# A change to a kernel

A Trainium2 kernel in raw Bass. Each change is traced through the code before it is run; then its result is given, and at the end why.

## The inputs

The reference program's inputs, by name, type and shape:

~~~text
x: float32 [4, 1024, 256]
ctx_1024: float32 [4, 77, 256]
mask_BxS2_ik1: int32 [4, 77]
g_xattn: float32 [2]
g_ffn: float32 [2]
L0_ffn_gate_w: float32 [8, 256]
L0_ffn_gate_b: float32 [8]
L0_ffn_w1: float32 [8, 256, 256]
L0_ffn_b1: float32 [8, 256]
L0_ffn_w3: float32 [8, 256, 256]
L0_ffn_b3: float32 [8, 256]
L0_ffn_w2: float32 [8, 256, 256]
L0_ffn_b2: float32 [8, 256]
L0_ffn_ws1: float32 [512, 256]
L0_ffn_bs1: float32 [512]
L0_ffn_ws3: float32 [512, 256]
L0_ffn_bs3: float32 [512]
L0_ffn_ws2: float32 [256, 512]
L0_ffn_bs2: float32 [256]
L1_xattn_Wq: float32 [256, 16]
L1_xattn_bq: float32 [16]
L1_xattn_Wk: float32 [256, 16]
L1_xattn_bk: float32 [16]
L1_xattn_Wv: float32 [256, 16]
L1_xattn_bv: float32 [16]
L1_xattn_Wo: float32 [256, 256]
L1_xattn_bo: float32 [256]
L1_ffn_w_gate: int32 [768, 256]
L1_ffn_w_up: int32 [768, 256]
L1_ffn_w_down: int32 [256, 768]
~~~

## The kernel

This version passes the check below. Parts that the changes do not touch are left out, as marked.

~~~python
from contextlib import ExitStack
import concourse.bass as bass
from concourse import mybir
B, S, D, KV = 4, 1024, 256, 77
NE, F = 8, 256
SF, LF = 512, 768
DH, NH = 16, 16
P = 128
KD = D // P
T = B * S
GT = 4
NG = T // (P * GT)
# ... lines 13 to 41 left out
def flamingo_kernel(nc, i, out):
    ctx = ExitStack()
    with ctx:
        sems = {}
        def sem(name):
            if name not in sems:
                sems[name] = ctx.enter_context(nc.semaphore(name))
            return sems[name]
# ... lines 50 to 130 left out
        xin, xinr = zip(*(w1.put_turned(f"xin{p}", [P, GT, D]) for p in range(2)))
# ... lines 132 to 254 left out
        bank = ctx.enter_context(nc.psum_tensor("bank", [P, 8, 512], F32))
# ... lines 256 to 286 left out
        def above_zero(n):
            return not isinstance(n, int) or n > 0
# ... lines 289 to 299 left out
        def _(sp):
            def small(dst, src, name="small_in"):
                sp.dma_start(dst, src).then_inc(sem(name), 16)
            def load_x(g, p):
                if above_zero(GT * (g - 1)):
                    sp.wait_ge(sem("x1_done"), GT * (g - 1))
# ... lines 306 to 311 left out
            def store_mid(f, p):
                sp.wait_ge(sem("x1_done"), GT * (f + 1))
                sp.wait_ge(sem("shared_done"), pairs(f + 1))
                sp.dma_start(rows(xmid, f), x1[p]).then_inc(sem(f"mid_out{p}"), 16)
            def store_late(f):
                sp.wait_ge(sem("n2Tl_done"), KD * (f + 1))
# ... lines 318 to 431 left out
            for u in range(NU):
# ... lines 433 to 438 left out
                if u == 6:
                    sp.wait_ge(sem("t2_done"), halves(NG - 1))
                    sp.wait_ge(sem("x1_done"), GT * NG)
# ... lines 442 to 482 left out
        def _(pool):
# ... lines 484 to 507 left out
            def rstd_first(g):
# ... lines 509 to 512 left out
                if g >= 2:
                    pool.wait_ge(sem("probs_done"), GT * (g - 1))
# ... lines 515 to 535 left out
            def scatter(f, p, ks=(0, 1), tiles=range(GT)):
                pool.wait_ge(sem("pos_done"), f + 1)
                for k in ks:
# ... lines 539 to 638 left out
                pool.wait_ge(sem("filled"), 4)
                pool.memset(attnT[96:97, :, :], 1.0).then_inc(sem("filled"), 1)
                pool.wait_ge(sem("filled"), 5)
            pool.wait_ge(sem("y_mm_done"), NU)
            pool.wait_ge(sem("y_done"), NU)
            for s in range(3):
                pool.wait_ge(sem(f"tile_out{s}"), 16 * len(range(s, NU, 3)))
            def paced(b, c, j, m):
                pool.wait_ge(sem("g3_done"), m)
                gather(b, c, range(j, j + 1))
            def after_up(v, m, j):
                pool.wait_ge(sem("u_done"), MS * (NG + v) + m + 1)
                gather(0, 1, range(j, j + 1))
            gather(0, 0, range(GT))
            pool.wait_ge(sem("d_done"), pairs(NG) + 2)
            gather(0, 1, range(0, 1))
            after_up(1, 0, 1)
            after_up(1, 1, 2)
            rstd3(0, 0, "n3_done")
            after_up(1, 2, 3)
            gather(1, 0, range(0, 1))
            pool.wait_ge(sem("t3_done"), KD)
            gather(1, 0, range(1, 2))
            pool.wait_ge(sem("d_done"), pairs(NG) + 4)
            rstd3(0, 1, "n3_done")
            gather(1, 0, range(2, 3))
            pool.wait_ge(sem("u_done"), MS * (NG + 2) + 1)
            gather(1, 0, range(3, 4))
            fill_attn()
            gather(1, 1, range(0, 1))
            pool.wait_ge(sem("u_done"), MS * (NG + 2) + 2)
            gather(1, 1, range(1, 2))
            pool.wait_ge(sem("s3_done"), GB)
            gather(1, 1, range(2, 3))
            pool.wait_ge(sem("u_done"), MS * (NG + 2) + 3)
            gather(1, 1, range(3, 4))
            rstd3(1, 0, "n4_done")
            rstd3(0, 2, "n3_done")
            rstd3(1, 1, "n4_done")
            gather(2, 0, range(0, 3))
            rstd3(0, 3, "n3_done")
            paced(2, 0, 3, 1)
            paced(2, 1, 0, 3)
            rstd3(0, 4, "n3_done")
            paced(2, 1, 1, 6)
            paced(2, 1, 2, 7)
            rstd3(1, 2, "n4_done")
            paced(2, 1, 3, 9)
            paced(3, 0, 0, 10)
            rstd3(1, 3, "n4_done")
            paced(3, 0, 1, 11)
            paced(3, 0, 2, 12)
            paced(3, 0, 3, 13)
            rstd3(0, 5, "n3_done")
            paced(3, 1, 0, 15)
            paced(3, 1, 1, 16)
            rstd3(1, 4, "n4_done")
            paced(3, 1, 2, 18)
            paced(3, 1, 3, 20)
            rstd3(1, 5, "n4_done")
            rstd3(0, 6, "n3_done")
            rstd3(0, 7, "n3_done")
            rstd3(1, 6, "n4_done")
            rstd3(1, 7, "n4_done")
        @block.scalar
        def _(act):
            def copy(dst, src):
                return act.activation(dst, src, ACT.Copy)
            def stage_high(c, dst, n):
                act.wait_ge(sem(f"stage_in{c}"), 16 * n)
                copy(dst, stage[c]).then_inc(sem(f"high_done{c}"), 1)
            def expert_high(g):
                if g >= 6:
                    act.wait_ge(sem("setup_copied"), 8)
                    act.wait_ge(sem("l1_out"), 64)
                stage_high(g % 3, w2h[:, g, :], g // 3 + 3)
            def ln2_apply(g, p, tiles=range(GT)):
                if g >= 2:
                    act.wait_ge(sem(f"scattered{p}"), g // 2 * (2 * GT * 16))
                act.wait_ge(sem("shift1"), halves(g) if g else tiles[-1] // 2 + 1)
# ... lines 719 to 725 stand in the diff
                    copy(n1T[:, k, :], bank[:, banks[k], :]).then_inc(sem("n1T_done"), 1)
            def t1_copy_half(h):
                act.wait_ge(sem("t1_done"), h + 1)
                copy(n1T[:, :, 2 * h * P:(2 * h + 2) * P], bank[:, 4 + h, :].rearrange("p (k n) -> p k n", k=KD))\
                    .then_inc(sem("n1T_done"), 1)
            def softmax(g, tiles=range(GT)):
                act.wait_ge(sem("negmax_done"), 2 * halves(g))
                act.wait_ge(sem("pt_done"), halves(g - 1))
                act.wait_ge(sem("pscale_done"), 2 * halves(g - 1))
                for j in tiles:
                    act.activation(probs[:, j, :], bank[:, 6, j * P:j * P + KV], ACT.Exp, bias=negmax[:, j:j + 1],
                                   scale=rstd1[g % 2][:, j:j + 1], accum_out=psums[:, j:j + 1]).then_inc(sem("probs_done"), 1)
            def softmax_half(h):
                act.wait_ge(sem("negmax_done"), 2 * h + 2)
                for j in range(2 * h, 2 * h + 2):
                    act.activation(probs[:, j, :], bank[:, 6 - 4 * h, (j % 2) * P:(j % 2) * P + KV], ACT.Exp,
                                   bias=negmax[:, j:j + 1], scale=rstd1[0][:, j:j + 1],
                                   accum_out=psums[:, j:j + 1]).then_inc(sem("probs_done"), 1)
            def pt_copy(g):
                act.wait_ge(sem("pv_done"), GT * g)
                act.wait_ge(sem("pt_done"), halves(g))
                copy(probsT, bank[0:KV, 7, :]).then_inc(sem("probsT_done"), 1)
            def pt_copy_half(h):
                act.wait_ge(sem("pt_done"), h + 1)
                copy(probsT[:, 2 * h * P:(2 * h + 2) * P], bank[0:KV, 2 if h else 7, 0:2 * P]).then_inc(sem("probsT_done"), 1)
            def silu(f, m):
                act.wait_ge(sem("u_done"), MS * f + m + 1)
                if above_zero(MS * f + m - 1):
                    act.wait_ge(sem("hl_done"), MS * f + m - 1)
                n = slice(0, now(f) * P)
                act.activation(sil[m % 2][:, n], up_bank(f, m)[0], ACT.Silu, bias=bs13[:, 0, m:m + 1])\
                    .then_inc(sem("silu_done"), 1)
            def hidden_high(f, m):
                act.wait_ge(sem("h_done"), MS * f + m + 1)
                if above_zero(f):
                    act.wait_ge(sem("d_done"), pairs(f))
                n = slice(0, now(f) * P)
                copy(hh[:, m, n], sil[m % 2][:, n]).then_inc(sem("hh_done"), 1)
            def t2_copy(g, ks=range(KD)):
                act.wait_ge(sem("t2_done"), halves(g))
                act.wait_ge(sem("n2T_out"), 32 * min(g, HALVED))
                for k in ks:
                    copy(n2Th[:, k, :], bank[:, 4 + k, :]).then_inc(sem("n2Th_done"), 1)
            def t2_copy_half(h):
                act.wait_ge(sem("t2_done"), h + 1)
                copy(n2Th[:, :, 2 * h * P:(2 * h + 2) * P], bank[:, 4 + 2 * h, :].rearrange("p (k n) -> p k n", k=KD))\
                    .then_inc(sem("n2Th_done"), 1)
            def logit_copy(f):
                if above_zero(f):
                    act.wait_ge(sem("gate_done"), f)
                act.wait_ge(sem("gateT_done"), f + 1)
                copy(logitT, bank[0:2 * NE, 7, :]).then_inc(sem("logitT_done"), 1)
            def route_exp(f):
                act.wait_ge(sem("dlog_done"), f + 1)
                act.activation(elog, dlog, ACT.Exp).then_inc(sem("elog_done"), 1)
            def keys_copy():
                act.wait_ge(sem("setup_mm"), 1)
                act.activation(kT.rearrange("j b s -> j (b s)"), bank[0:DH, 2, 0:B * KV], ACT.Identity, bias=bqk[:, 1:2])\
                    .then_inc(sem("setup_copied"), 1)
                act.activation(vT.rearrange("j b s -> j (b s)"), bank[:, 7, 0:B * KV], ACT.Identity, bias=bvr)\
                    .then_inc(sem("setup_copied"), 1)
            def queries_copy():
                act.wait_ge(sem("setup_mm"), 2)
                for m in range(KD):
                    copy(kq0[:, m, :, :].rearrange("p b s -> p (b s)"), bank[:, piece_bank(2, m), 0:B * KV])\
                        .then_inc(sem("setup_copied"), 1)
                copy(kb0, bank[0:KV, piece_bank(2, 1), 400:400 + B]).then_inc(sem("setup_copied"), 1)
            def outs_copy(h):
                act.wait_ge(sem("setup_mm"), 3 + h)
                act.wait_ge(sem("filled"), 3)
                copy(vo0[0:KV, 2 * h:2 * h + 2, :].rearrange("p b d -> p (b d)"), bank[0:KV, piece_bank(3 + h, 0), :])\
                    .then_inc(sem("setup_copied"), 1)
            def biases_copy():
                act.wait_ge(sem("setup_mm"), 5)
                copy(b13c.rearrange("p m e -> p (m e)"), bank[:, piece_bank(5, 0), 0:4 * NE]).then_inc(sem("setup_copied"), 1)
            def step(g, p, nxt=True):
# ... lines 802 to 824 stand in the diff
                ln2_apply(g, p, second)
                hidden_high(f, 3)
                if g == 1:
                    expert_high(0)
                route_exp(f)
                t2_copy(g, (0,))
                t2_copy(g, (1,))
                if nxt:
                    softmax(g + 1, first)
# ... lines 834 to 839 stand in the diff
                             (bs13.rearrange("p a m -> p (a m)"), i["bs13"]), (bs2f, i["bs2"].partition_broadcast(3))):
                act.dma_start(dst, src).then_inc(sem("small_in"), 16)
            t1_copy_half(0)
            t1_copy_half(1)
            for c in range(2):
                stage_high(c, wsh[:, c, :], 1)
            stage_high(2, wsh[:, 2, :], 1)
            act.wait_ge(sem("small_in"), 16 * 6)
            act.activation(gains, gains_raw, ACT.Tanh).then_inc(sem("gains_done"), 1)
            softmax_half(0)
            softmax_half(1)
            pt_copy_half(0)
            t1_copy(1, (0, 3))
            pt_copy_half(1)
            for c in range(3):
                stage_high(c, wsh[:, 3 + c, :], 2)
            ln2_apply(0, 0, range(2))
            t2_copy_half(0)
            keys_copy()
            softmax(1)
            ln2_apply(0, 0, range(2, GT))
            pt_copy(1)
            t2_copy_half(1)
            for g in range(1, NG):
                step(g, g % 2, nxt=(g + 1 < NG))
            f = NG - 1
            def weights_high(u):
                act.wait_ge(sem(f"stage_in{u % 3}"), 16 * (EARLY[u % 3] + u // 3 + 1))
                if u >= 2:
                    act.wait_ge(sem("hm_done"), u - 1)
                copy(wph[u % 2], wraw[u % 3]).then_inc(sem("high_done0"), 1)
            logit_copy(f)
            silu(f, 0)
            hidden_high(f, 0)
            silu(f, 1)
            hidden_high(f, 1)
            silu(f, 2)
            hidden_high(f, 2)
            silu(f, 3)
            route_exp(f)
            hidden_high(f, 3)
            weights_high(0)
            def rows_high(u):
                n = KD * (P2 if pair(u) else P)
                act.wait_ge(sem("tx_done"), u + 1)
                copy(xTh[u % 2][:, 0:n], bank[:, 4 + u % 2, 0:n]).then_inc(sem("xTh_done"), 1)
            def silu_of(u):
                if pair(u):
                    at = tile_slot(u)
                    e = act.value_load(tile_expert[0:1, at:at + 1], min_val=0, max_val=NE - 1)
                    act.wait_ge(sem("ha_done"), at + 1)
                    if u >= 2:
                        act.wait_ge(sem("hTl_done"), u - 1)
                    for m in range(2):
                        n = slice(m * P2, (m + 1) * P2)
                        act.activation(hb[u % 2][:, n], bank[:, 2 * (u % 2), n], ACT.Silu,
                                       bias=b13c[:, m:m + 1, bass.ds(e, 1)].rearrange("p m e -> p (m e)"))\
                            .then_inc(sem("silu2_done"), 1)
                else:
                    act.wait_ge(sem("hb_done"), tile_slot(u) - NP + 1)
                    act.activation(hb[u % 2][:, 0:F], hb[u % 2][:, 0:F], ACT.Silu).then_inc(sem("silu2_done"), 1)
            def high_of(u):
                if u >= 2:
                    act.wait_ge(sem("y_mm_done"), u - 1)
                if pair(u):
                    act.wait_ge(sem("h2_done"), 2 * (tile_slot(u) + 1))
                    copy(hTh[u % 2], hb[u % 2]).then_inc(sem("hTh_done"), 1)
                else:
                    act.wait_ge(sem("th_done"), tile_slot(u) - NP + 1)
                    copy(hTh[u % 2][:, 0:KD * P], bank[:, 6 + u % 2, KD * P:2 * KD * P]).then_inc(sem("hTh_done"), 1)
            def out_copy(u):
                n = D * (2 if pair(u) else 1)
                if u >= 3:
                    act.wait_ge(sem(f"tile_out{u % 3}"), 16 * (u // 3))
                act.wait_ge(sem("y_mm_done"), u + 1)
                copy(yg[u % 3].rearrange("p j d -> p (j d)")[:, 0:n], bank[:, 6 + u % 2, 0:n]).then_inc(sem("y_done"), 1)
            act.wait_ge(sem("table_done"), 3)
            rows_high(0)
            weights_high(1)
            rows_high(1)
# ... lines 920 to 946 left out
            def copy_n3(u, ks=range(KD)):
                if u >= GB:
                    act.wait_ge(sem("s3_done"), u - 1)
                for k in ks:
# ... lines 951 to 961 left out
            def copy_n4(u, ks=range(KD)):
# ... lines 963 to 967 left out
                for k in ks:
# ... lines 969 to 1028 left out
            norm4(0, first)
            norm4(0, second)
            copy_n4(0, (0,))
            copy_n4(0, (1,))
            for b in range(B):
                nxt = b + 1 < B
                u = (b + 1) * GB
                if b == 0:
                    norm4(1, first)
                if b == 0:
                    norm4(1, second)
                silu3(b, 0, 0)
                if nxt:
                    norm3(u, first)
                if b == 0:
                    copy_n4(1, (0,))
                high3(b, 0, 0)
                if b == 0:
                    copy_n4(1, (1,))
                silu3(b, 0, 1)
                if nxt:
                    norm3(u, second)
                silu3(b, 0, 2)
                high3(b, 0, 1)
                if nxt:
                    copy_n3(u, (0,))
                if nxt:
                    copy_n3(u, (1,))
                silu3(b, 0, 3)
                high3(b, 0, 2)
                if nxt:
                    norm3(u + 1, first)
                if nxt:
                    norm3(u + 1, second)
                silu3(b, 0, 4)
                high3(b, 0, 3)
                if nxt:
                    copy_n3(u + 1, (0,))
                if nxt:
                    copy_n3(u + 1, (1,))
                high3(b, 0, 4)
                silu3(b, 0, 5)
                high3(b, 0, 5)
                if nxt:
                    softmax3(b + 1)
                silu3(b, 1, 0)
                silu3(b, 1, 1)
                high3(b, 1, 0)
                silu3(b, 1, 2)
                high3(b, 1, 1)
                high3(b, 1, 2)
                silu3(b, 1, 3)
                if nxt:
                    norm4(u, first)
                high3(b, 1, 3)
                if nxt:
                    norm4(u, second)
                silu3(b, 1, 4)
                high3(b, 1, 4)
                silu3(b, 1, 5)
                if nxt:
                    copy_n4(u, (0,))
                high3(b, 1, 5)
                if nxt:
                    norm4(u + 1, first)
                if nxt:
                    copy_n4(u, (1,))
                if nxt:
                    norm4(u + 1, second)
                if nxt:
                    copy_n4(u + 1, (0,))
                if nxt:
                    copy_n4(u + 1, (1,))
        @block.tensor
        def _(pe):
            mm = pe.matmul
            def turn(out, rows):
                return pe.transpose(out.bitcast(F32R), rows, identr)
            def keep_warm(n, b=1):
                for _ in range(n):
# ... lines 1109 to 1121 stand in the diff
                if g:
                    pe.wait_ge(sem("probs_done"), GT * g)
                for j in range(GT):
                    o = bank[:, 6, j * P:j * P + KV]
                    for k in range(KD):
                        mm(o, n1T[:, k, j * P:(j + 1) * P], ctxC[:, k, b, :], start=(k == 0), stop=False)
                    last = mm(o, onesb, barred[:, b, :], start=False, stop=True)
                last.then_inc(sem("s_done"), 1)
            def probs_t(g):
                pe.wait_ge(sem("probs_done"), GT * (g + 1))
                if g >= 2:
                    pe.wait_ge(sem("rrow_done"), g - 1)
                else:
                    pe.wait_ge(sem("setup_copied"), 2)
                for j in range(GT):
                    last = turn(bank[0:KV, 7, j * P:(j + 1) * P], probsr[:, j, :])
                last.then_inc(sem("pt_done"), 1)
            def values(g, b, tiles=range(GT)):
                pe.wait_ge(sem("probsT_done"), halves(g))
                pe.wait_ge(sem("n2Tl_done"), KD * g if g > 1 else 1)
# ... lines 1142 to 1150 stand in the diff
                        last = turn(bank[:, 4 + k, j * P:(j + 1) * P], n2r[p][:, j, k * P:(k + 1) * P])
                last.then_inc(sem("t2_done"), 1)
            def three(o, ah, al, bh, bl, first, final):
                mm(o, ah, bh, start=first, stop=False)
                mm(o, ah, bl, start=False, stop=False)
                return mm(o, al, bh, start=False, stop=final)
            def high_first(f):
                return () if f == 0 else (0, 1) if f < HALVED else (0,)
            def high_rows_first(f, n):
                ms = high_first(f)
                if 1 in ms:
                    pe.wait_ge(sem("h_done"), MS * f)
                for k in range(KD):
                    pe.wait_ge(sem("n2Th_done"), KD * f + k + 1)
                    for m in ms:
                        s, o = slice(m * P, (m + 1) * P), up_bank(f, m)[0]
                        mm(o, wsh[:, k, s], n2Th[:, k, n], start=(k == 0), stop=False)
                        mm(o, wsl[:, k, s], n2Th[:, k, n], start=False, stop=False)
                for k in range(KD):
                    pe.wait_ge(sem("n2Tl_done"), KD * f + k + 1)
                    for m in ms:
                        s, o = slice(m * P, (m + 1) * P), up_bank(f, m)[0]
                        mm(o, wsh[:, k, s], n2Tl[:, k, n], start=False, stop=(k == KD - 1))
            def up(f, m, between=None):
                if f == 0 and m == 0:
                    pe.wait_ge(sem("n2Tl_done"), 1)
                    pe.wait_ge(sem("n2Th_done"), 1)
                if f == 0 and m == 3:
                    pe.wait_ge(sem("ctx_centred"), 1 + KD)
                if m == 2 and f <= 5:
                    pe.wait_ge(sem("setup_copied"), (2, 2, 5, 6, 7, 8)[f])
                if f < HALVED:
                    if f and m < 2:
                        pe.wait_ge(sem("h_done"), MS * (f - 1) + m + 3)
                    elif f:
                        pe.wait_ge(sem("shared_done"), pairs(f))
                elif f == HALVED and m == 0:
                    pe.wait_ge(sem("h_done"), MS * f)
                elif m < 2:
                    pe.wait_ge(sem("shared_done"), pairs(f) if m else pairs(f - 1) + 1)
                else:
                    pe.wait_ge(sem("h_done"), MS * f + m - 1)
                n = slice(0, now(f) * P)
                for w, o in enumerate(up_bank(f, m)):
                    if w == 0 and m in high_first(f):
                        if m == 0:
                            high_rows_first(f, n)
                        if between:
                            between()
                        continue
                    for k in range(KD):
                        c = KD * w + k
                        s = slice(m * P, (m + 1) * P)
                        last = three(o, wsh[:, c, s], wsl[:, c, s], n2Th[:, k, n], n2Tl[:, k, n], k == 0, k == KD - 1)
                    if w == 0 and between:
                        between()
                last.then_inc(sem("u_done"), 1)
            def down_parts(tiles, lo, hi):
                halves = (tiles[0:2], tiles[2:])
                if lo:
                    return [(j, k) for j in tiles for k in range(lo, hi)]
                return [(j, k) for half in halves for k in range(lo, hi) for j in half]
            def down(f, lo, hi, high=None, low=None, tiles=None, base=0):
                high, low = hh if high is None else high, hl if low is None else low
                tiles = range(now(f)) if tiles is None else tiles
                if lo == 0:
                    if f == 0:
                        pe.wait_ge(sem("low_done1"), 2)
                        pe.wait_ge(sem("low_done2"), 2)
                        pe.wait_ge(sem("bias_ready"), 2)
                    pe.wait_ge(sem("h_done"), MS * f + (2 if f < HALVED else MS - 1))
                waited = lo
                places = [bank[:, base + j if f >= NG else down_bank(f, j), 0:D] for j in range(GT)]
                for j, k in down_parts(tiles, lo, hi):
                    if (j, k) == (2, 0):
                        pe.wait_ge(sem("h_done"), MS * f + MS)
                    if k == 0 and j % 2 == 0:
                        for both in (j, j + 1):
                            mm(places[both], ones3, bs2, start=True, stop=False)
                    if k >= waited:
                        pe.wait_ge(sem("hh_done"), MS * f + k + 1)
                        pe.wait_ge(sem("hl_done"), MS * f + k + 1)
                        waited = k + 1
                    c, s = 4 + k // 2, slice((k % 2) * D, (k % 2 + 1) * D)
                    t = slice(j * P, (j + 1) * P)
                    last = three(places[j], high[:, k, t], low[:, k, t], wsh[:, c, s], wsl[:, c, s], False, k == MS - 1)
                    if k == MS - 1 and j % 2:
                        last.then_inc(sem("d_done"), 1)
            def gate(g):
                if g == 0:
                    pe.wait_ge(sem("bias_ready"), 1)
                pe.wait_ge(sem("n2Tl_done"), KD * (g + 1))
                pe.wait_ge(sem("n2Th_done"), KD * (g + 1))
                pe.wait_ge(sem("probsT_done"), min(halves(g + 1), halves(NG - 1)))
                if above_zero(g):
                    pe.wait_ge(sem("rrow_done"), g)
                for k in range(KD):
                    mm(bank[0:2 * NE, 7, :], gw[:, k, :], n2Th[:, k, :], start=(k == 0), stop=False)
                    last = mm(bank[0:2 * NE, 7, :], gw[:, k, :], n2Tl[:, k, :], start=False, stop=(k == KD - 1))
                last.then_inc(sem("gateT_done"), 1)
            def gate_back(f):
                pe.wait_ge(sem("logitT_done"), f + 1)
                for j in range(GT):
                    last = pe.transpose(bank[:, 7, 2 * j * NE:2 * (j + 1) * NE], logitT[:, j * P:(j + 1) * P], ident[0:2 * NE, 0:2 * NE])
                last.then_inc(sem("gate_done"), 1)
            def rank(f):
                pe.wait_ge(sem("routed_done"), f + 1)
                pe.wait_ge(sem("base_done"), f + 1)
                o = bank[:, 7, 0:GT * NE].rearrange("p (j e) -> p j e", j=GT)
                mm(o, tri, routed, start=True, stop=False)
                for j in range(GT - 1):
                    mm(o[:, j + 1:GT, :], onesb, routed[:, j:j + 1, :].broadcast_to([P, GT - 1 - j, NE]),
                       start=False, stop=False, skip_group_check=True)
                mm(o, onesb, rank_base.unsqueeze(1).broadcast_to([P, GT, NE]), start=False, stop=True).then_inc(sem("rank_done"), 1)
            def keys():
                pe.wait_ge(sem("l1_in"), 16 * 7)
                for k in range(KD):
                    mm(bank[0:DH, 2, 0:B * KV], wk[:, k, :], ctxT[:, :, k, :], start=(k == 0), stop=(k == KD - 1))
                for k in range(KD):
                    last = mm(bank[:, 7, 0:B * KV], wv[:, k, :], ctxT[:, :, k, :], start=(k == 0), stop=(k == KD - 1))
                last.then_inc(sem("setup_mm"), 1)
            def queries():
                pe.wait_ge(sem("setup_copied"), 2)
                pe.wait_ge(sem("shared_done"), pairs(2))
                for m in range(KD):
                    mm(bank[:, piece_bank(2, m), 0:B * KV], wqT[:, m * P:(m + 1) * P], kT.rearrange("j b s -> j (b s)"), start=True, stop=True)
                for b in range(B):
                    last = mm(bank[0:KV, piece_bank(2, 1), 400 + b:401 + b], kT[:, b, :], bqk[:, 0:1], start=True, stop=True)
                last.then_inc(sem("setup_mm"), 1)
            def outs(h):
                pe.wait_ge(sem("bias_ready"), 3)
                pe.wait_ge(sem("shared_done"), pairs(3 + h))
                for b in (2 * h, 2 * h + 1):
                    o = bank[0:KV, piece_bank(3 + h, 0), (b % 2) * D:(b % 2 + 1) * D]
                    last = mm(o, vT[:, b, :], wo[:, 0, :], start=True, stop=True)
                last.then_inc(sem("setup_mm"), 1)
            def biases():
                pe.wait_ge(sem("l1_in"), 16 * 7)
                pe.wait_ge(sem("shared_done"), pairs(5))
                for m in range(4):
                    last = pe.transpose(bank[:, piece_bank(5, 0), m * NE:(m + 1) * NE], b13r[:, m * P:(m + 1) * P], ident[0:NE, 0:NE])
                last.then_inc(sem("setup_mm"), 1)
            def step(g, b, bn, p, nxt=True):
                f = g - 1
# ... lines 1295 to 1300 stand in the diff
                    outs(g - 4)
                if g == 6:
                    biases()
                up(f, 1)
                if g == 1:
                    probs_t(1)
                if g == 1:
                    t2_half(1)
# ... lines 1309 to 1326 stand in the diff
            def t1_half(h):
                if h:
                    pe.wait_ge(sem("x_half"), 16)
                else:
                    pe.wait_ge(sem("x_in0"), 16)
                for k in range(KD):
                    for j in range(2):
                        last = turn(bank[:, 4 + h, (2 * k + j) * P:(2 * k + j + 1) * P], xinr[0][:, 2 * h + j, k * P:(k + 1) * P])
                last.then_inc(sem("t1_done"), 1)
            def scores_half(h):
                pe.wait_ge(sem("n1T_done"), h + 1)
                for j in range(2):
                    o, t = bank[:, 6 - 4 * h, j * P:j * P + KV], 2 * h + j
                    for k in range(KD):
                        mm(o, n1T[:, k, t * P:(t + 1) * P], ctxC[:, k, 0, :], start=(k == 0), stop=False)
                    if h == 0 and j == 0:
                        pe.wait_ge(sem("mask_ready"), 1)
                    last = mm(o, onesb, barred[:, 0, :], start=False, stop=True)
                last.then_inc(sem("s_done"), 1)
            def probs_t_half(h):
                pe.wait_ge(sem("probs_done"), 2 * h + 2)
                for j in range(2):
                    last = turn(bank[0:KV, 2 if h else 7, j * P:(j + 1) * P], probsr[:, 2 * h + j, :])
                last.then_inc(sem("pt_done"), 1)
            def values_half(h):
                pe.wait_ge(sem("probsT_done"), h + 1)
                for j in range(2):
                    mm(bank[:, 4 + h, j * D:(j + 1) * D], probsT[:, (2 * h + j) * P:(2 * h + j + 1) * P], ctxr[:, 0, :],
                       start=True, stop=True).then_inc(sem("pv_done"), 1)
            def t2_half(h):
                pe.wait_ge(sem("n2_done"), 2 * h + 2)
                if h:
                    pe.wait_ge(sem("probs_done"), 2 * GT)
                else:
                    pe.wait_ge(sem("x1_done"), 2)
                for k in range(KD):
                    for j in range(2):
                        last = turn(bank[:, 4 + 2 * h, (2 * k + j) * P:(2 * k + j + 1) * P], n2r[0][:, 2 * h + j, k * P:(k + 1) * P])
                last.then_inc(sem("t2_done"), 1)
            def t1_second():
                pe.wait_ge(sem("x_in1"), 16)
                for k, at in enumerate((0, 3)):
                    for j in range(GT):
                        last = turn(bank[:, at, j * P:(j + 1) * P], xinr[1][:, j, k * P:(k + 1) * P])
                    last.then_inc(sem("t1_done"), 1)
            pe.wait_ge(sem("pool_const"), 3)
            keep_warm(6)
            t1_half(0)
            pe.wait_ge(sem("ctx_in"), 16)
            pe.wait_ge(sem("pool_const"), 6)
            for k in range(KD):
                last = mm(bank[:, 6, 0:KV], mean_of, ctxT[:, 0, k, :], start=(k == 0), stop=(k == KD - 1))
            last.then_inc(sem("ctx_mean"), 1)
            t1_half(1)
            keep_warm(1)
            pe.wait_ge(sem("ctx_centred"), 1)
            scores_half(0)
            scores_half(1)
            keep_warm(4)
            pe.wait_ge(sem("ctxr_in"), 32)
            pe.wait_ge(sem("pool_const"), 18)
            probs_t_half(0)
            keep_warm(2)
            t1_second()
            values_half(0)
            probs_t_half(1)
            values_half(1)
            keep_warm(1)
            scores(1, 0)
            pe.wait_ge(sem("ctx_rest"), 48)
            pe.wait_ge(sem("n1T_done"), KD * 2)
            for k in range(KD):
                last = mm(bank[:, 3, 0:(B - 1) * KV], mean_of, ctxT[:, 1:B, k, :], start=(k == 0), stop=(k == KD - 1))
            last.then_inc(sem("ctx_mean"), 1)
            t2_half(0)
            keys()
            for c in range(3):
                pe.wait_ge(sem(f"low_done{c}"), 1 if c else 2)
            for g in range(1, NG):
                step(g, g // GB, min(g + 1, NG - 1) // GB, g % 2, nxt=(g + 1 < NG))
# ... lines 1407 to 1439 left out
            pe.wait_ge(sem("n2Tl_done"), KD * NG)
# ... lines 1441 to 1443 left out
            pe.wait_ge(sem("n2Tl_done"), KD * NG)
            keep_warm(8, 4)
            pe.wait_ge(sem("shared_done"), pairs(NG))
            def tx(u):
# ... lines 1448 to 1451 left out
                for k in range(KD):
                    for j in range(tiles):
                        at = (tiles * k + j) * P
                        last = turn(bank[:, 4 + u % 2, at:at + P], xgr[u % 4][:, j, k * P:(k + 1) * P])
# ... lines 1456 to 1482 left out
            def th(u):
# ... lines 1484 to 1486 left out
                for k in range(KD):
                    last = turn(bank[:, 6 + p, (KD + k) * P:(KD + k + 1) * P], hbr[p][:, k * P:(k + 1) * P])
# ... lines 1489 to 1540 left out
            def t3(u, ks=range(KD)):
# ... lines 1542 to 1546 left out
                for k in ks:
                    for j in range(GT):
                        last = turn(bank[:, 4 + 2 * (u % GB) + k, j * P:(j + 1) * P], n3r[:, u % GB, j, k * P:(k + 1) * P])
# ... lines 1550 to 1568 left out
            def t4(u):
# ... lines 1570 to 1572 left out
                for k in range(KD):
                    for j in range(GT):
                        last = turn(bank[:, base + k, j * P:(j + 1) * P], n4r[:, j, k * P:(k + 1) * P])
# ... lines 1576 to 1685 left out
        def _(dve):
# ... lines 1687 to 1723 left out
            def row_max(g):
                dve.wait_ge(sem("s_done"), halves(g))
                dve.wait_ge(sem("probs_done"), GT * g)
# ... lines 1727 to 1739 left out
            def prob_scale(g):
                dve.wait_ge(sem("probs_done"), GT * (g + 1))
# ... lines 1742 to 1744 left out
            def prob_scale_half(h):
                n = slice(2 * h, 2 * h + 2)
                dve.wait_ge(sem("probs_done"), 2 * h + 2)
# ... lines 1748 to 1750 left out
            def residual_half(h):
                dve.wait_ge(sem("pscale_done"), 2 * h + 2)
                dve.wait_ge(sem("pv_done"), 2 * h + 2)
                for j in range(2 * h, 2 * h + 2):
                    stt(x1[0][:, j, :], bank[:, 4 + h, (j % 2) * D:(j % 2 + 1) * D], pscale[:, j:j + 1], xin[0][:, j, :],
                        ALU.mult, ALU.add).then_inc(sem("x1_done"), 1)
            def ln2_stats_half(h):
                n = slice(2 * h, 2 * h + 2)
                for j in range(2 * h, 2 * h + 2):
                    dve.wait_ge(sem("x1_done"), j + 1)
# ... lines 1761 to 1768 left out
            def t2_low_half(h):
                dve.wait_ge(sem("n2Th_done"), h + 1)
                n = slice(2 * h * P, (2 * h + 2) * P)
                tt(n2Tl[:, :, n], bank[:, 4 + 2 * h, :].rearrange("p (k n) -> p k n", k=KD), n2Th[:, :, n], ALU.subtract)\
                    .then_inc(sem("n2Tl_done"), 1)
            def residual1(g, p, turns, tiles=range(GT)):
                dve.wait_ge(sem("pscale_done"), 2 * halves(g))
                if above_zero(turns * 16):
                    dve.wait_ge(sem(f"mid_out{p}"), turns * 16)
                for j in tiles:
                    dve.wait_ge(sem("pv_done"), GT * g + (j // 2 + 1) * 2)
                    stt(x1[p][:, j, :], bank[:, 4 + j // 2, (j % 2) * D:(j % 2 + 1) * D], pscale[:, j:j + 1], xin[p][:, j, :],
                        ALU.mult, ALU.add).then_inc(sem("x1_done"), 1)
            def ln2_stats(g, p, tiles=range(GT)):
                for j in tiles:
                    dve.wait_ge(sem("x1_done"), GT * g + j + 1)
# ... lines 1785 to 1788 left out
            def t2_low(g, ks=range(KD)):
                for k in ks:
                    dve.wait_ge(sem("n2Th_done"), KD * g + k + 1)
                    tt(n2Tl[:, k, :], bank[:, 4 + k, :], n2Th[:, k, :], ALU.subtract).then_inc(sem("n2Tl_done"), 1)
# ... lines 1793 to 1850 left out
            def route_d2(f, p, turns):
# ... lines 1852 to 1857 left out
                if above_zero(turns * (2 * GT * 16)):
# ... lines 1859 to 2088 left out
            def x2(u, ks=(0, 1), tiles=range(GT)):
                b, c = u // GB, u % GB
                if ks[0] == 0 and tiles[0] == 0:
# ... lines 2092 to 2095 left out
                for k in ks:
# ... lines 2097 to 2156 left out
            def n4_low(u, ks=range(KD)):
                base = 6 - 2 * (u % GB)
                for k in ks:
# ... lines 2160 to 2419 left out
~~~

## The check

Each version is built for the chip and then run in the instruction-level simulator with its race detector on. The run must end, and the outputs must be finite and agree with the reference within bounds. A version can fail by a data race, a semaphore race, a deadlock, NaN or inf, wrong values, a read of memory that it has not written, or a refusal by the build. The simulator fills memory that was never written with NaN and refuses most reads of bytes that still belong to an earlier tile. The race detector takes semaphore waits and drains, with what follows from them, as order. Queue order serves between TensorE's matmuls and transposes, except in the row-tile case below; on another engine it does not order a compute instruction's write after an earlier compute instruction's read, whatever the distance. It also counts as data races, when nothing orders them, two engines on one PSUM bank and 32-partition quadrant, reads included; two matmuls from different row tiles of one tiling mode into one bank and quadrant; and two Pool instructions in which different Q7 cores both read or both write the same 16 partitions, the cores being counted from each operand's start partition. A wait on an engine's compute instruction covers its earlier compute instructions. Most reads of SBUF or PSUM bytes last written under another tensor's name are refused, padding included.

## Change 1, to the kernel above

~~~diff
--- before.py
+++ after.py
@@ -719,7 +719,7 @@
                 for j in tiles:
                     act.activation(n2[p][:, j, :], x1[p][:, j, :], ACT.Identity, bias=nb2[:, j:j + 1],
                                    scale=rstd2[:, j:j + 1]).then_inc(sem("n2_done"), 1)
-            def t1_copy(g, banks=(4, 5), ks=range(KD)):
+            def t1_copy(g, banks=(6, 6), ks=range(KD)):
                 act.wait_ge(sem("s_done"), halves(g - 1))
                 for k in ks:
                     act.wait_ge(sem("t1_done"), KD * g + k + 1)
@@ -802,23 +802,21 @@
                 f = g - 1
                 first, second = range(2), range(2, GT)
                 silu(f, 0)
-                if g > 1:
-                    pt_copy(g)
                 if g == 3:
                     queries_copy()
                 if 4 <= g < 6:
                     outs_copy(g - 4)
                 if g == 6:
                     biases_copy()
+                if nxt and g > 1:
+                    t1_copy(g + 1, ks=(0,))
                 silu(f, 1)
                 hidden_high(f, 0)
                 logit_copy(f)
+                if nxt:
+                    t1_copy(g + 1, ks=(1,) if g > 1 else (0, 1))
                 silu(f, 2)
                 hidden_high(f, 1)
-                if nxt:
-                    t1_copy(g + 1, ks=(0,))
-                if nxt:
-                    t1_copy(g + 1, ks=(1,))
                 hidden_high(f, 2)
                 ln2_apply(g, p, first)
                 silu(f, 3)
@@ -834,6 +832,8 @@
                 if nxt:
                     softmax(g + 1, second)
                 expert_high(g)
+                if nxt:
+                    pt_copy(g + 1)
             for dst, src in ((gains_raw[:, 0:2], i["g_xattn"].partition_broadcast(P)),
                              (gains_raw[:, 2:4], i["g_ffn"].partition_broadcast(P)),
                              (gbias, i["gate_b"].partition_broadcast(P)), (gwf.rearrange("p k e -> p (k e)"), i["gate_w"]),
@@ -1109,13 +1109,13 @@
                     mm(bank[:, b, 0:P], ident, ident, start=True, stop=True)
             def t1(g, rows_in, ks=range(KD)):
                 pe.wait_ge(sem(f"x_in{g % 2}"), 16 * (g // 2 + 1))
-                if above_zero(GT * g):
-                    pe.wait_ge(sem("x1_done"), GT * g)
-                if above_zero(KD * (g - 1)):
-                    pe.wait_ge(sem("n2Tl_done"), KD * (g - 1))
                 for k in ks:
+                    if k:
+                        pe.wait_ge(sem("n1T_done"), KD * g + k)
+                    else:
+                        pe.wait_ge(sem("probs_done"), GT * g)
                     for j in range(GT):
-                        last = turn(bank[:, 4 + k, j * P:(j + 1) * P], rows_in[:, j, k * P:(k + 1) * P])
+                        last = turn(bank[:, 6, j * P:(j + 1) * P], rows_in[:, j, k * P:(k + 1) * P])
                     last.then_inc(sem("t1_done"), 1)
             def scores(g, b):
                 pe.wait_ge(sem("n1T_done"), KD * (g + 1))
@@ -1142,9 +1142,8 @@
                 for j in tiles:
                     mm(bank[:, 4 + j // 2, (j % 2) * D:(j % 2 + 1) * D], probsT[:, j * P:(j + 1) * P],
                        ctxr[:, bass.ds(b, 1), :].rearrange("s a d -> s (a d)"), start=True, stop=True).then_inc(sem("pv_done"), 1)
-            def t2(g, p, nxt):
+            def t2(g, p):
                 pe.wait_ge(sem("n2_done"), GT * (g + 1))
-                pe.wait_ge(sem("n1T_done"), KD * (g + 2 if nxt else g + 1))
                 pe.wait_ge(sem("x1_done"), GT * (g + 1))
                 for k in range(KD):
                     for j in range(GT):
@@ -1295,6 +1294,8 @@
                 up(f, 0)
                 if g > 1:
                     probs_t(g)
+                if nxt and g > 1:
+                    t1(g + 1, xinr[1 - p], (0,))
                 if g == 3:
                     queries()
                 if 4 <= g < 6:
@@ -1309,18 +1310,18 @@
                 values(g, b, range(2))
                 values(g, b, range(2, GT))
                 gate(f)
+                if nxt:
+                    t1(g + 1, xinr[1 - p], (1,) if g > 1 else (0,))
                 up(f, 2)
+                if g == 1:
+                    t1(2, xinr[1 - p], (1,))
                 gate_back(f)
-                if nxt:
-                    t1(g + 1, xinr[1 - p], (0,))
-                if nxt:
-                    t1(g + 1, xinr[1 - p], (1,))
                 up(f, 3)
                 if nxt:
                     scores(g + 1, bn)
                 rank(f)
                 down(f, 0, 2)
-                t2(g, p, nxt)
+                t2(g, p)
                 down(f, 2, MS)
                 if not nxt:
                     gate(g)
~~~

### Trace

1. The diff, hunk by hunk.
   - ACT `t1_copy` default banks go from (4, 5) to (6, 6).
   - ACT `step` loses `pt_copy(g)` after `silu(f, 0)`. For g > 1, `t1_copy` k=0 moves ahead of `silu(f, 1)` and k=1 goes after `logit_copy(f)`. At g = 1 both follow `logit_copy`.
   - The end of ACT `step` gains `pt_copy(g + 1)` (bank 7, `probsT`).
   - PE `t1` writes bank 6 for both k. Its `x1_done` and `n2Tl_done` waits become `probs_done` for k=0 and `n1T_done` for k=1.
   - PE `t2` loses its `n1T_done` wait and the `nxt` argument.
   - PE `step` moves `t1` k=0 to after `probs_t(g)` and k=1 to after `gate(f)`. At g = 1, k=0 follows `gate(0)` and k=1 follows `up(0, 2)`. The `t2` call matches its new signature.

2. Meaning of the counts. `scores_half` increments `s_done` twice for group 0 and `scores` once per later group, and `row_max(g)` waits `halves(g)`. So `halves(g)` is g+2, which also fits `pt_done` and `t2_done`. `t1_done` and `n1T_done` gain two per group, so `KD * g + k + 1` names exactly group g, part k.

3. Does the first half-turn into bank 6 overwrite live scores? In step 2, `t1(3, ..., (0,))` waits `probs_done` >= 12, which is softmax(0) to softmax(2). `softmax(2)` reads bank 6 on ACT, and it waited `negmax_done` >= 8, which covers both halves of the DVE maximum. The writer therefore follows both readers of scores(2). Last trip, g = NG-2: the wait is GT*(NG-1), the same form.

4. Does k=1 overwrite k=0 before it is copied? For t1(3), k=1 waits `n1T_done` >= 7. Groups 0 to 2 give 6, and `t1_copy(3, ks=(0,))` gives the seventh. That increment is on the ACT copy itself, so its read of bank 6 is complete.

5. Does `scores(g + 1)` write bank 6 over the second turned half? It waits `n1T_done` >= `KD * (g + 2)`; for scores(3) that is 8, both copies. Each score group begins with start=True and finishes before the next tile's group starts, so leftover transpose data cannot enter a sum. The Trainium skill's PSUM page says first_mm clears the bits of the whole bank and overwrites the addressed elements.

6. Step 1 differs: `t2_half(1)` writes bank `4 + 2 * h` = 6, and ACT `t2_copy_half(1)` and DVE `t2_low_half(1)` read it. Can `t1(2, ..., (0,))` land on that? Its own wait, `probs_done` >= 8, says nothing of those readers. But it is queued behind `gate(0)`, which waits `n2Tl_done` >= 2 and `n2Th_done` >= 2; both halves increment those after their reads. PE waits in program order, so the write follows. k=1 waits `n1T_done` >= 5, from the first part of `t1_copy(2, ks=(0, 1))`.

7. ACT side of step 1: `logit_copy(0)` needs `gateT_done`, from `gate(0)`. Then `t1_copy` needs `t1_done` 5, queued next on PE. Part 1 needs 6, issued after `up(0, 2)`, which waits only `setup_copied` >= 2, from `keys_copy` before the loop. No circle there. `t1_copy(1, (0, 3))` still names its banks explicitly.

8. `n1T` overwritten while scores(g) reads it? `t1_copy(g + 1)` waits `s_done` >= `halves(g)`, scores(g) finished. The early copy in step g is safe.

9. Banks 4 and 5 with the waits removed. `values(g)` waits `n2Tl_done` >= `KD * g`, the end of reading t2(g-1). `t2(g)` waits `x1_done` >= `GT * (g + 1)`, the residual's read of the values. At g = 1, bank 4 is freed by `n2Tl_done`, and bank 5's previous reader, `residual_half(1)`, precedes `n2_done` 4, which `t2_half(1)` awaited earlier on PE. The dropped `n1T_done` wait guarded t1 data no longer there.

10. Other users of bank 6 in its newly occupied window: `up_bank`, `down_bank` and `piece_bank` are left out. The setup pieces wait `shared_done` and are guarded at `up(f, 2)` by `setup_copied`, which points at the shared network's banks. The printed lines name bank 6 only for the context mean, scores, softmax and `t2_half(1)` before the tail. Nothing shown conflicts.

11. `pt_copy` coverage: the prologue has `pt_copy(1)`, and steps 1 to NG-2 now give 2 to NG-1. Each group is copied once. Its overwrite of `probsT` waits `pv_done` >= `GT * g`, values(g-1) done, and its read of bank 7 waits `pt_done` for its own group.

12. Who may write bank 7 during that copy? `gate(f)` in step g waits `probsT_done` >= `halves(f + 1)` = `halves(g)`, exactly pt_copy(g). DVE's rank reading precedes, since `probs_t(g)` waits `rrow_done` >= g-1. Bank 7 has no unordered pair.

13. Can the early `pt_copy` deadlock? At the end of ACT step 2 it waits for `probs_t(3)`, behind `up(2, 0)`. That needs `h_done` >= 8, `n2Th_done` and `n2Tl_done` of group 2, whose silu and t2 copies stand earlier on ACT. `probs_t(3)` needs softmax(3), also earlier, and `rrow_done` >= 2, from rank(1) in PE step 2, whose `route_exp(1)` is earlier too. None of these needs `silu(2, 0)` by its printed data. A circle would arise only if DVE placed the row write of group 1 behind the hidden product of (2, 0). That DVE order is left out, so it stays open.

14. Can the early `t1_copy` deadlock? In step 2, k=0 needs PE past `up(1, 0)` and `probs_t(2)`, and pt_copy(2) already awaited these. At g = 3, ACT `queries_copy` precedes k=0, while PE issues t1 k=0 before `queries()`; t1 waits only earlier softmax work and its input. k=1 needs `gate(f)`, which `logit_copy(f)` awaited just before. For late f, `up(f, 2)` waits `h_done` >= MS*f+1, fed by `silu(f, 0)`. No printed edge turns back.

15. Input reads: `t1(g + 1)` still waits `x_in`. `load_x(g+1)` waits `x1_done` >= `GT * g`, met by the residual of the preceding step. Refill of `xin` remains behind a residual that follows t1, through copy, scores and softmax. The SP order is partly unseen.

16. Operands: transposes into fp32 bank 6, four times 128 columns, fill 2 KiB, one bank. ACT reads the same PSUM region and writes SBUF. All are legal forms already used on other banks.

17. Weighing: the riskiest new access is `t1(2)` k=0 on bank 6 after `t2_half(1)`, closed by the `n2Tl_done` and `n2Th_done` waits in `gate(0)`. Later groups are closed by `probs_done` and `n1T_done`. The remaining doubt is a hang through the unseen DVE order against the earlier `pt_copy`. The forecast is that the version should pass.

Verdict before the run: it passes the check (chance of passing: 80 in 100).

### Result

The version passed the check. It also gave the right result on a Trainium2 chip.

## Why change 1 passed

A near version failed with a data race:

~~~text
PsumBankConflict: PSUM bank conflict (core 0): DVE READ(bank) and the earlier Activation READ(bank) both use PSUM bank 6, partitions 0-31, and nothing orders them: the earlier instruction is Activation instruction #38 and engine DVE is only synchronized with Activation instructions through #36.
Prior Instruction I-3929 : ACT Activation wait:S[t1_done]>=5 out=[dt.float32@n1T_114_set:[[1024, 128], [1, 512]]] in=[dt.float32@bank_set+3072:[[4096, 128], [1, 512]], 0, 1, 0] func=ActivationFunctionType.Copy  update:S[n1T_done]++1
[cut]
~~~

From that version to this one:

~~~diff
--- before.py
+++ after.py
@@ -809,5 +809,5 @@
                 if g == 6:
                     biases_copy()
-                if nxt:
+                if nxt and g > 1:
                     t1_copy(g + 1, ks=(0,))
                 silu(f, 1)
@@ -815,5 +815,5 @@
                 logit_copy(f)
                 if nxt:
-                    t1_copy(g + 1, ks=(1,))
+                    t1_copy(g + 1, ks=(1,) if g > 1 else (0, 1))
                 silu(f, 2)
                 hidden_high(f, 1)
@@ -1307,6 +1307,4 @@
                     probs_t(1)
                 if g == 1:
-                    t1(2, xinr[1 - p], (0,))
-                if g == 1:
                     t2_half(1)
                 values(g, b, range(2))
@@ -1314,6 +1312,8 @@
                 gate(f)
                 if nxt:
-                    t1(g + 1, xinr[1 - p], (1,))
+                    t1(g + 1, xinr[1 - p], (1,) if g > 1 else (0,))
                 up(f, 2)
+                if g == 1:
+                    t1(2, xinr[1 - p], (1,))
                 gate_back(f)
                 up(f, 3)
~~~

It could most easily have broken in step 1, where bank 6 serves twice. `t2_half(1)` writes it (`4 + 2 * h`). ACT `t2_copy_half(1)` and then DVE `t2_low_half(1)` read it, and `t1(2, ...)` now writes it too. The wait of `t1` itself, `probs_done` >= 8, covers neither reader. What keeps it right is its place behind `gate(0)`, which waits `n2Tl_done` >= 2 and `n2Th_done` >= 2: the DVE read has ended before the transpose, so also before the ACT copy at `t1_done` >= 5.

The near version issued `t1(2, xinr[1 - p], (0,))` ahead of `t2_half(1)` and copied it right after `silu(f, 0)`. Its message gives that copy as Activation #38, with DVE synchronized only through #36. Likely #36 is `t2_copy_half(1)` and the unnamed DVE read is `t2_low_half(1)`: nothing orders it against the copy. By the same code `t2_half(1)` would also have overwritten the first part before its copy.

The deciding rule is in the check and the message: two engines on one PSUM bank and quadrant need an order, reads included. The Trainium skill's PSUM page says the same of the chip. Later groups have no `t2_half`; there `probs_done` and `n1T_done` guard bank 6.

The trace in hindsight. The forecast was right. Step 6 decided it: it named `t2_half(1)` with both its readers and closed them with the waits of `gate(0)`, the place where the near version failed. Recounted: `GT * 2` is 8, `KD * 2 + 1` is 5, and `KD * (0 + 1)` is 2. Steps 2, 10, 12, 13 and 15 lean on left-out lines: `halves`, the bank tables, what follows `rrow_done`, the DVE order and part of the SP order. In step 13, `h_done` >= 8 at `up(2, 0)` also depends on the unprinted `HALVED`. The pass settles the hang left open in step 13 for the simulator, and the right result on the chip settles it for that run.

To carry over. When transposes move to a PSUM bank that a prologue or first trip also uses, check that trip separately: every engine's last read of the earlier contents must be awaited before the new write, even where the steady-state waits are sound.
